# A change to a kernel

A Trainium2 kernel in raw Bass. Each change is traced through the code before it is run; then its result is given, and at the end why.

## The inputs

From the reference program:

~~~python
kernel_name = 'mk_hybrid_d1_jaxref_r8_982b76'
~~~

The reference program's inputs, by name, type and shape:

~~~text
L0_attn_a_x: float32 [4, 512, 128]
L0_attn_a_Wq: float32 [128, 128]
L0_attn_a_bq: float32 [128]
L0_attn_a_Wk: float32 [128, 128]
L0_attn_a_bk: float32 [128]
L0_attn_a_Wv: float32 [128, 128]
L0_attn_a_bv: float32 [128]
L0_attn_a_Wo: float32 [128, 128]
L0_attn_a_bo: float32 [128]
L0_attn_b_norm_g: float32 [128]
L0_attn_b_norm_b: float32 [128]
L0_attn_b_Wconcept: float32 [128, 128]
L0_attn_b_bconcept: float32 [128]
L0_attn_b_Wcg: float32 [128, 128]
L0_attn_b_bcg: float32 [128]
L0_attn_b_Wfg: float32 [64, 128]
L0_attn_b_bfg: float32 [64]
L0_attn_b_Wtg: float32 [1, 128]
L0_attn_b_btg: float32 [1]
L0_attn_b_Wband: float32 [4, 128]
L0_attn_b_bband: float32 [4]
L0_attn_b_Wsp: float32 [128, 128]
L0_attn_b_freq_importance: float32 [64]
L0_attn_b_log_decay: float32 [64]
L0_attn_b_frequencies: float32 [64]
L0_attn_b_dt: float32 [64]
L0_attn_b_Wgate: float32 [128, 128]
L0_attn_b_bgate: float32 [128]
L0_attn_b_Wfs: float32 [128, 128]
L0_attn_b_output_scale: float32 [1]
L0_attn_b_norm2_g: float32 [128]
L0_attn_b_norm2_b: float32 [128]
L0_attn_b_W1: float32 [512, 128]
L0_attn_b_b1: float32 [512]
L0_attn_b_W2: float32 [128, 512]
L0_attn_b_b2: float32 [128]
L0_ffn_W1: float32 [8, 512, 128]
L0_ffn_W2: float32 [8, 128, 512]
L0_ffn_Wr: float32 [8, 128]
~~~

## The kernel

This version passes the check below. Parts that the changes do not touch are left out, as marked.

~~~python
import math
from contextlib import ExitStack
import concourse.bass as bass
import numpy as np
from concourse import mybir
ALU = mybir.AluOpType
ACT = mybir.ActivationFunctionType
AX = mybir.AxisListType
F32 = mybir.dt.float32
BF16 = mybir.dt.bfloat16
I32 = mybir.dt.int32
U32 = mybir.dt.uint32
P = 128
B, S, D = 4, 512, 128
NT = B * S // P
TPB = S // P
# ... lines 17 to 45 left out
    def __init__(self, engine, semaphore, base=0):
        self.engine, self.semaphore, self.count, self.base = engine, semaphore, 0, base
# ... lines 48 to 56 left out
def phase_semaphores(nc, ctx, tag):
# ... lines 58 to 61 left out
    def sem(name):
        made.append(nc.alloc_semaphore(f"{tag}_{name}"))
# ... lines 64 to 66 left out
def bc(ap, n, at):
    shape = list(ap.shape)
    return ap.unsqueeze(at).to_broadcast(shape[:at] + [n] + shape[at:])
# ... lines 70 to 74 left out
def over_slot_tiles(engine, step, steps=NSLOT + 3, begin=0):
# ... lines 76 to 82 left out
class Router:
    def __init__(self, nc, ctx, c, mw, pads, xs_dram, s_weights):
        def sb(name, shape, dt=F32):
            return ctx.enter_context(nc.sbuf_tensor(f"r_{name}", shape, dt))
# ... lines 87 to 100 left out
        self.before = sb("before", [P, NT + 1, NE], BF16)
# ... lines 102 to 169 left out
    def highest(self, dve, g, src, k):
# ... lines 171 to 173 left out
        ch.link(dve.tensor_tensor(work, src[:, ts, :], bc(top, NE, 2), ALU.is_equal))
        ch.link(dve.tensor_tensor(work, work, bc(self.c["falling"][:, :], GT, 1), ALU.mult))
    def first_of(self, dve, g, k):
# ... lines 177 to 179 left out
        ch.link(dve.tensor_tensor(self.oh[:, k, ts, :], work, bc(first, NE, 2), ALU.is_equal))
    def choice(self, dve, g, part):
# ... lines 182 to 187 left out
        elif part == 1:
# ... lines 189 to 191 left out
        elif part == 2:
# ... lines 193 to 215 left out
    def slots(self, dve, g):
        ch, ts = self.chain, slice(g * GT, (g + 1) * GT)
        dve.wait_ge(self.s_rank, g + 1)
        ch.link(dve.tensor_tensor(self.pos[:, ts, :], self.rank_sums(g).rearrange("p (t e) -> p t e", e=NE),
                                  bc(self.c["region"][:, :], GT, 1), ALU.add))
# ... lines 221 to 225 left out
    def plan(self, dve, s):
# ... lines 227 to 244 left out
        ch.link(dve.tensor_tensor(passed, bc(self.tiles_upto[:, :], n, 1), bc(place, NE, 2), ALU.is_le))
        ch.did(dve.tensor_reduce(eid, passed, AX.X, ALU.add))
        ch.link(dve.tensor_tensor(passed_tiles, passed, bc(change[:, :], n, 1), ALU.mult))
# ... lines 248 to 291 left out
    def transposes(self, pe, g):
# ... lines 293 to 295 left out
        for t in range(GT):
            mm = pe.transpose(self.bank_t(g)[:, t * P:(t + 1) * P], self.rows[:, 0, GT * g + t, 0:D],
                              self.c["ident"][:, :])
# ... lines 299 to 348 left out
class Experts:
    SHAPES = {"xg": ([P, 4, ROW], F32), "xgT": ([P, 2, P], F32), "w1": ([P, 2, DFF], F32), "hT": ([P, 2, DFF], F32),
              "y": ([P, 4, D], F32), "target": ([P, 4], F32), "targeti": ([P, 4], U32), "ytok": ([P, 2, NT, D], F32)}
    def __init__(self, ps, x, c, mw, router, xs_dram, ys_dram, s_weights):
        self.ps, self.x, self.c, self.mw, self.router = ps, x, c, mw, router
        self.xs_dram, self.ys_dram, self.s_weights = xs_dram, ys_dram, s_weights
    def begin(self, sem, buffers, staged):
# ... lines 356 to 370 left out
        self.s_res = [[sem(f"results_loaded{k}_{g}") for g in range(NG)] for k in range(2)]
# ... lines 372 to 374 left out
    def psX(self):
        return self.ps[:, 0, 0:P]
    def psH(self, u):
        return self.ps[:, 2 + u % 2, :]
    def psY(self, u):
        return self.ps[:, 6 + u % 2, 0:D]
# ... lines 381 to 422 left out
    def tensor(self, pe, i, u):
        j = i
        if active(j):
# ... lines 426 to 430 left out
            pe.transpose(self.psX(), self.xg[:, u, 0:D], self.c["ident"][:, :]).then_inc(self.s_x, 1)
# ... lines 432 to 494 left out
def last_experts(nc, experts, out):
    with ExitStack() as ctx:
# ... lines 497 to 502 left out
        def _(dve):
# ... lines 504 to 506 left out
        def _(act):
# ... lines 508 to 511 left out
        def _(pe):
            over_slot_tiles(pe, lambda i, u: experts.tensor(pe, i, u))
        @block.sync
        def _(sp):
# ... lines 516 to 519 left out
        def _(pool):
# ... lines 521 to 532 left out
def attention(nc, ps, x, x_rows, c, consts, att, parts_dram, router, turns, experts, store, load_moe_weights, load_ssm_weights):
    with ExitStack() as ctx:
        def sb(name, shape, dt=F32):
            return ctx.enter_context(nc.sbuf_tensor(f"at_{name}", shape, dt))
# ... lines 537 to 571 left out
        s_pr, s_rot, s_v = sem("projected"), sem("rotated"), sem("values")
# ... lines 573 to 580 left out
        bankA = lambda k: ps[:, k % 3, :]
        bankB = lambda k: ps[:, 3 + k % 3, :]
        bankO, bankM = ps[:, 6, :], ps[:, 7, :]
        tail_bank = lambda b, r: ps[:, 4 + r % 2, :] if b == B - 1 else bankM
        router_bank = lambda g: bankM if g < NG - 2 else ps[:, 1, :]
# ... lines 586 to 603 left out
        PLACE = {(h, k): (n, S * bank + col) for n, ch in enumerate(B_CHUNKS) for h, k, bank, col in ch}
# ... lines 605 to 627 left out
        def _(pe):
            def transposed(b):
# ... lines 630 to 632 left out
                for t in range(TPB):
                    mm = pe.transpose(ps[:, b % 2, t * P:(t + 1) * P], xn[:, b % 2, t, :], c["ident"][:, :])
                mm.then_inc(s_t, 1)
            def project(b):
                pe.wait_ge(s_xc, b + 1)
                for m in range(4):
                    if b:
                        pe.wait_ge(s_rot, 4 * (b - 1) + m + 1)
                    pe.matmul(ps[:, 2 + m, :], w["wqk"][:, m * P:(m + 1) * P], xnT[:, b % 2, :],
                              start=True, stop=True).then_inc(s_pr, 1)
                if b >= 2:
                    pe.wait_ge(s_v, b - 1)
                for t in range(TPB):
                    mm = pe.matmul(ps[:, 6 + b % 2, t * P:(t + 1) * P], xnT[:, b % 2, t * P:(t + 1) * P],
                                   w["wv"][:, :], start=True, stop=True)
                mm.then_inc(s_pr, 1)
            def a_chunk(u, k):
                n, slot = NA * u + k, u % SLOTS
                if k == 0:
                    pe.wait_ge(s_hat[slot], 96 * (u // SLOTS + 1))
                if n >= 3:
                    pe.wait_ge(s_ar, n - 2)
                for h, t, col in A_CHUNKS[k]:
                    pe.matmul(bankA(n)[:, col:col + (t + 1) * P], hatq[0:MROW, slot, h, t * P:(t + 1) * P],
                              hatk[0:MROW, slot, h, 0:(t + 1) * P], start=True, stop=True)
                    mm = pe.matmul(bankA(n)[:, col + t * P:col + (t + 1) * P], c["ident_bf"][:, :],
                                   c["mask_q_bf"][:, :], start=False, stop=True, skip_group_check=True)
                mm.then_inc(s_a, 1)
            def b_chunk(u, k):
                n, slot = NB_ * u + k, u % SLOTS
                if k == 0:
                    pe.wait_ge(s_md, 16 * (u + 1))
                if n >= 3:
                    pe.wait_ge(s_e, n - 2)
                for h, t, bank, col in B_CHUNKS[k // 2]:
                    if bank == k % 2:
                        mm = pe.matmul(bankB(n)[:, col:col + WIDTH[t]], hatk[0:KROWS, slot, h, t * P:(t + 1) * P],
                                       hatq[0:KROWS, slot, h, t * P:S], start=True, stop=True)
                mm.then_inc(s_b, 1)
            def pv(u, t):
                b, g = u // GROUPS, u % GROUPS
                pe.wait_ge(s_e, NB_ * u + (8 if t < 2 else 10))
                pe.wait_ge(s_causal, 4 * u + t + 1)
                if t == 0:
                    if u:
                        pe.wait_ge(s_oc, u)
                    if g == 0:
                        pe.wait_ge(s_vx, b + 1)
                for h in range(HG):
                    chunk, col = PLACE[h, t]
                    mm = pe.matmul(bankO[32 * h:32 * h + 32, t * P:S], vext[:, t, HG * g + h, :],
                                   pt[:, u % 2, chunk, col:col + WIDTH[t]],
                                   start=(t == 0), stop=(t == TPB - 1), skip_group_check=True)
                if t == TPB - 1:
                    mm.then_inc(s_pv, 1)
            def max_rows(u):
                pe.wait_ge(s_mh, 2 * (u + 1))
                if u:
                    bank_m_read(("rows", u - 1))
                out = bankM.bitcast(BF16)
                for t in range(TPB):
                    mm = pe.transpose(out[0:2 * HG, t * P:(t + 1) * P],
                                      mh[:, t, :, :].rearrange("p i h -> p (i h)"), c["ident_bf"][:, :])
                mm.then_inc(s_mt, 1)
            def bank_m_read(use):
                what, n = use
                pe.wait_ge(*{"rows": (s_mc, n + 1), "tail": (s_tc, n + 1), "transposes": (router.s_tc, n + 1),
                             "logits": (router.s_lgc, n + 1), "ranks": (router.s_slot, n + 1)}[what])
            def tail(b, r):
                last, dst = b == B - 1, tail_bank(b, r)
                if r == 0:
                    pe.wait_ge(s_oc, GROUPS * (b + 1))
                if (b or r) and (not last or r >= 4):
                    pe.wait_ge(s_tc, 6 * b + r)
                elif r >= 2:
                    pe.wait_ge(s_tc, 6 * b + r - 1)
                if r == 5 and b == 0:
                    pe.wait_ge(s_wo, 32)
                for t in range(TPB):
                    to = dst[:, t * P:(t + 1) * P]
                    if r < 4:
                        mm = pe.transpose(to, oT(GROUPS * b + t)[:, r * P:(r + 1) * P], c["ident"][:, :])
                    elif r == 4:
                        mm = pe.transpose(to, on[:, t, :], c["ident"][:, :])
                    else:
                        mm = pe.matmul(to, onT[:, t * P:(t + 1) * P], w["wo"][:, :], start=True, stop=True)
                mm.then_inc(s_tt, 1)
# ... lines 720 to 725 stand in the diff
            for b in range(B):
# ... lines 727 to 732 stand in the diff
                for k in range(NA):
# ... lines 734 to 739 stand in the diff
            pe.wait_ge(s_rot, 4 * B)
            pe.wait_ge(s_ones, 16)
            used = ("rows", 0)
            for u in range(UNITS):
                for j in range(NA):
                    k = j // 2
                    if u + 2 < UNITS:
                        a_chunk(u + 2, j)
                    if j < NB_:
                        b_chunk(u, j)
                    if u and j in (2, 4, 6, 8):
                        pv(u - 1, k - 1)
                    if j == 4 and u + 1 < UNITS:
                        bank_m_read(used)
                        max_rows(u + 1)
                        used = ("rows", u + 1)
                    if j % 2 and (u, k) in TAIL:
                        bank_m_read(used)
                        b, r = TAIL[u, k]
                        tail(b, r)
                        used = ("tail", 6 * b + r)
                    if j % 2 and (u, k) in ROUTE_PE:
                        bank_m_read(used)
                        used = ROUTE_PE[u, k]
                        route(*used)
            def expert(i):
                experts.tensor(pe, i, i % 4)
            for t in range(TPB):
                pv(UNITS - 1, t)
            tail(B - 1, 0)
            tail(B - 1, 1)
            router.transposes(pe, 2)
            tail(B - 1, 2)
            tail(B - 1, 3)
            expert(0)
            router.logits(pe, 2)
            tail(B - 1, 4)
            expert(1)
            tail(B - 1, 5)
            expert(2)
            expert(3)
            router.ranks(pe, 2)
            expert(4)
            router.totals(pe, 1)
            expert(5)
            pe.wait_ge(router.s_off, 4)
            router.transposes(pe, 3)
            expert(6)
            router.logits(pe, 3)
            expert(7)
            expert(8)
            expert(9)
            router.ranks(pe, 3)
            expert(10)
            router.totals(pe, 2)
            over_slot_tiles(pe, lambda i, u: experts.tensor(pe, i, u), begin=11)
        @block.vector
        def _(dve):
            ch = Chain(dve, s_chain)
            def moments(b):
                dve.wait_ge(s_x[b], 16)
                for t in range(b * TPB, (b + 1) * TPB):
                    ch.did(dve.bn_stats(stats[:, t, :], x[:, t, :]))
                ch.settle()
                for t in range(b * TPB, (b + 1) * TPB):
                    dve.bn_aggr(mv[:, t, :], stats[:, t, :]).then_inc(s_mv, 1)
            def normalize(b):
                ts = slice(b * TPB, (b + 1) * TPB)
                dve.wait_ge(s_std, b + 1)
                ch.link(dve.reciprocal(rstd[:, ts], std[:, ts]))
                if b >= 2:
                    dve.wait_ge(s_t, b - 1)
                for t in range(TPB):
                    n = b * TPB + t
                    dve.tensor_scalar(xn[:, b % 2, t, :], x[:, n, :], mv[:, n, 0:1], rstd[:, n:n + 1],
                                      ALU.subtract, ALU.mult).then_inc(s_xn, 1)
            def rotate(b):
                for m in range(4):
                    dve.wait_ge(s_pr, 5 * b + m + 1)
                    if m % 2 == 0 and b:
                        dve.wait_ge(s_full, 2 * (b - 1) + m // 2 + 1)
                    dve.scalar_tensor_tensor(rot[:, m // 2, m % 2, :], ps[:, 2 + m, :], w["qk_bias"][:, m:m + 1],
                                             w["rotary"][:, m, :], ALU.add, ALU.mult).then_inc(s_rot, 1)
            def values(b):
                dve.wait_ge(s_pr, 5 * b + 5)
                dve.tensor_tensor(vall[:, b * TPB:(b + 1) * TPB, :],
                                  ps[:, 6 + b % 2, :].rearrange("p (t d) -> p t d", d=D),
                                  bc(w["bv"][:, :], TPB, 1), ALU.add).then_inc(s_v, 1)
# ... lines 828 to 835 left out
            def constants_bf():
# ... lines 837 to 840 left out
                for k in ("ident", "mask_q"):
                    dve.tensor_copy(c[k + "_bf"][:, :], c[k][:, :]).then_inc(s_bf, 1)
            def a_max(u, k):
# ... lines 844 to 848 left out
                h, t, _ = chunk[0]
# ... lines 850 to 863 left out
            def tail(b, r):
                bank = tail_bank(b, r)
                dve.wait_ge(s_tt, 6 * b + r + 1)
                if r < 4:
                    o = bank.rearrange("p (h c) -> p h c", c=32)
# ... lines 869 to 874 left out
                    dve.tensor_tensor(on[:, r, :].rearrange("p (h d) -> p h d", d=DH), o[:, :, 0:DH],
                                      bc(rden[:, :], DH, 2), ALU.mult).then_inc(s_tc, 1)
                elif r == 4:
                    dve.tensor_copy(onT[:, :], bank).then_inc(s_tc, 1)
                else:
                    dve.wait_ge(s_bo, b + 1)
                    xb = x[:, b * TPB:(b + 1) * TPB, :]
                    dve.tensor_tensor(xb, bank.rearrange("p (t d) -> p t d", d=D), xb, ALU.add).then_inc(s_tc, 1)
# ... lines 883 to 963 left out
        def _(act):
# ... lines 965 to 971 left out
            def copy_xnT(b):
# ... lines 973 to 975 left out
                act.activation(xnT[:, b % 2, :], ps[:, b % 2, :], ACT.Copy).then_inc(s_xc, 1)
# ... lines 977 to 996 left out
            def place_values(b):
                if b:
                    act.wait_ge(s_pv, GROUPS * b)
                else:
                    act.wait_ge(s_fill, 2)
                    act.wait_ge(s_v, B)
# ... lines 1003 to 1080 left out
        def _(pool):
            def sums(b):
                for k in range(2):
                    pool.wait_ge(s_rot, 4 * b + 2 * k + 2)
# ... lines 1085 to 1106 left out
            for b in range(B):
                xb = x[:, b * TPB:(b + 1) * TPB, :]
                pool.tensor_tensor(xb, xb, bc(w["bo"][:, :], TPB, 1), ALU.add).then_inc(s_bo, 1)
# ... lines 1110 to 1163 left out
        def _(sp):
# ... lines 1165 to 1167 left out
            def load_hats(u):
                b, g, slot = u // GROUPS, u % GROUPS, u % SLOTS
                of = lambda k, p: parts_dram[b, k, p].rearrange("(d h) t -> d h t", h=NH)[:, HG * g:HG * (g + 1), :]
                for i in range(3):
                    rows = slice(3 * i * DH, 3 * (i + 1) * DH)
                    sp.dma_start(hatq[rows, slot, :, :], bc(of(0, i), 3, 0)).then_inc(s_hat[slot], 16)
# ... lines 1174 to 1180 left out
            sp.dma_start(c["ident"][:, :], consts["ident"]).then_inc(s_ident, 16)
            for b in range(1, B):
                load_x(b)
            for k, v in consts.items():
                if k != "ident":
# ... lines 1186 to 1191 left out
            sp.dma_start(hatk[MROW:KROWS, :, :, :].rearrange("p s h t -> p (s h) t"),
                         bc(c["one_rows"][:, :], SLOTS * HG, 1)).then_inc(s_ones, 16)
# ... lines 1194 to 1265 left out
class Turns:
    EARLY = ("dt_row", "freq_row", "steps", "bias_rows", "fi_row", "fi_col", "log_decay")
    def __init__(self, nc, ctx, c, dram):
        def sb(name, shape, dt=F32):
            return ctx.enter_context(nc.sbuf_tensor(f"tu_{name}", shape, dt))
# ... lines 1271 to 1289 left out
    def angles(self, pool, part, temp, rows3):
# ... lines 1291 to 1316 left out
        elif part == 1:
# ... lines 1318 to 1320 left out
        elif part == 2:
            step = bc(self.w["steps"][:, :], NF, 2)
            across = lambda k: bc(row(k), TPB + 1, 1)
# ... lines 1324 to 1328 left out
        elif part == 3:
# ... lines 1330 to 1335 left out
        else:
            full, head, rest = self.w["bias_rows"][:, :], rows3[0], rows3[1]
            pick = lambda k: self.c["ident"][0:3, k:k + 1]
# ... lines 1339 to 1368 left out
def ssm(nc, ps, x, c, w, weights_loaded, tables_loaded, router, turns):
    with ExitStack() as ctx:
        def sb(name, shape, dt=F32):
            return ctx.enter_context(nc.sbuf_tensor(f"sm_{name}", shape, dt))
# ... lines 1373 to 1424 left out
        bankT = ps[:, 0, :]
        bankS = lambda i: ps[:, 1 + i % 3, 0:TOK]
        bankV = lambda b: ps[:, 4 + b % 2, :]
        bankB, bankW = ps[:, 6, :], ps[:, 7, :]
        bankK = lambda q: ps[:, (4, 6, 7, 5)[q], :]
        bankX = ps[:, 0, 0:256]
        bankU = lambda q, k: ps[:, 2 * (q % 2) + k, :]
        bankY = lambda b: ps[:, 4 + b, :]
        bankP = lambda b: ps[:, b % 2, :]
        bankH = lambda f: ps[:, 4 + f, :]
        bankL, bankO = ps[:, 2, :], ps[:, 3, :]
        router.begin(sem, x, lambda g: ps[:, 0, :], lambda g: ps[:, 1, :], lambda s: ps[:, 2, :])
# ... lines 1437 to 1441 left out
        def _(dve):
# ... lines 1443 to 1461 left out
            def turn_back(b):
# ... lines 1463 to 1467 left out
                for k, m in enumerate((m1, m2)):
                    dve.tensor_tensor(m, u, bc(fgcs[:, b % 2, k, :, :], 2, 2), ALU.mult).then_inc(s_m, 1)
# ... lines 1470 to 1478 left out
            def kernel_of(p):
                dve.wait_ge(s_pt, p + 1)
                by = bankW.rearrange("p (j h n) -> p j h n", j=TPB, h=2)
                for h in range(2):
                    b = 2 * p + h
                    dve.tensor_tensor(kk[:, :, b, :], by[:, :, h, :], bc(tg[:, tiles(b)], NF, 2),
# ... lines 1485 to 1516 left out
            def multiply(q):
# ... lines 1518 to 1522 left out
                twice = lambda a: bc(a.rearrange("p (b n) -> p b n", b=B), 2, 2)
# ... lines 1524 to 1633 left out
        def _(sp):
# ... lines 1635 to 1638 left out
        def _(pool):
# ... lines 1640 to 1665 left out
            def bias_x(b):
                pool.wait_ge(s_xh, TPB * (b + 1))
                xb = x[:, tiles(b), :]
                pool.tensor_tensor(xb, xb, bc(w["b2"][:, :], TPB, 1), ALU.add).then_inc(s_xb, 1)
# ... lines 1670 to 1713 left out
        def _(act):
# ... lines 1715 to 1751 left out
            for k in range(2):
                act.activation(chan[:, k, 0:S - 1], ps[:, k, 1:S], ACT.Copy).then_inc(s_cc, 1)
                act.activation(chan[:, k, S - 1:S], ps[:, 2, k * P:k * P + 1], ACT.Copy).then_inc(s_cc, 1)
# ... lines 1755 to 1771 left out
        def _(pe):
            pe.wait_ge(weights_loaded, 16 * (len(w) - 1))
            def transposed(b):
# ... lines 1775 to 1777 left out
                for t in range(TPB):
                    mm = pe.transpose(bankT[:, t * P:(t + 1) * P], xh[:, b % 2, t, :], c["ident"][:, :])
# ... lines 1780 to 1800 left out
            def powers(p):
# ... lines 1802 to 1804 left out
                for j in range(TPB):
                    mm = pe.transpose(bankW[:, j * P:(j + 1) * P], pw[:, j * P:(j + 1) * P], c["ident"][:, :])
# ... lines 1807 to 1815 left out
            def kernel_spectrum(q):
                n = LANES // 2
                if q < NQ - 1:
                    re, im = FOLDS[q]
                    pe.wait_ge(s_fk, (2, 6, 8)[q])
                    _, mm = pair(bankK(q)[:, 0:n], bankK(q)[:, n:2 * n], lambda k: table(3 * q + k), fk[:, re, :], fk[:, im, :])
# ... lines 1822 to 1858 left out
            def turns_by_channel():
                pe.wait_ge(s_mul, 4 * NQ)
                for k in range(2):
                    for j in range(TPB):
                        pe.transpose(ps[:, k, j * P:(j + 1) * P],
                                     trig[:, j, 2 * k:2 * k + 2, :].rearrange("p k n -> p (k n)"), c["ident"][:, :])
                    mm = pe.transpose(ps[:, 2, k * P:(k + 1) * P],
                                      trig[:, TPB, 2 * k:2 * k + 2, :].rearrange("p k n -> p (k n)"), c["ident"][:, :])
# ... lines 1867 to 1908 left out
            def transposed2(b):
# ... lines 1910 to 1912 left out
                for t in range(TPB):
                    mm = pe.transpose(bankL[:, t * P:(t + 1) * P], xh2[:, b * TPB + t, :], c["ident"][:, :])
# ... lines 1915 to 1960 left out
def constants():
# ... lines 1962 to 1964 left out
    return {
        "ident": np.eye(P, dtype=f),
# ... lines 1967 to 1977 left out
def place_constants(nc, ctx, dram):
    c = {k: ctx.enter_context(nc.sbuf_tensor(f"c_{k}", list(v.shape), F32)) for k, v in dram.items()}
    for name, shape, dt in (("eps", [P, 1], F32), ("minus_half", [P, 2, TPB], F32), ("one", [P, NE], F32),
                            ("ones_bf", [P, P], BF16), ("before_bf", [P, P], BF16), ("ident_bf", [P, P], BF16),
# ... lines 1982 to 2080 left out
def whole(nc, x_dram, out_dram, pads, consts, att, ssm_w, moe_w):
    whole_of = lambda t: t[tuple([slice(None)] * len(t.shape))]
    with ExitStack() as ctx:
        ps = ctx.enter_context(nc.psum_tensor("ps", [P, 8, S], F32))
# ... lines 2085 to 2109 left out
        experts = Experts(ps, x, c, mw, router, xs, ys, s_mw)
# ... lines 2111 to 2120 left out
        attention(nc, ps, x, x_rows, c, consts, att, parts, router, turns, experts, store, load_moe_weights, load_ssm_weights)
        ssm(nc, ps, x, c, sw, s_sw, s_tab, router, turns)
        last_experts(nc, experts, out_rows)
def kernel(**inputs):
# ... lines 2125 to 2129 left out
    for g, members in groups.items():
        aps[g] = {}
        for k, a in members.items():
            arrays[f"{g}_{k}_dram"] = a
            aps[g][k] = nc.dram_tensor(f"{g}_{k}_dram", a.shape, F32, kind="ExternalInput").ap()
# ... lines 2135 to 2142 left out
~~~

## The check

Each version is built for the chip and then run in the instruction-level simulator with its race detector on. The run must end, and the outputs must be finite and agree with the reference within bounds. A version can fail by a data race, a semaphore race, a deadlock, NaN or inf, wrong values, a read of memory that it has not written, or a refusal by the build. The simulator fills memory that was never written with NaN and refuses most reads of bytes that still belong to an earlier tile. The race detector takes semaphore waits and drains, with what follows from them, as order. Queue order serves between TensorE's matmuls and transposes, except in the row-tile case below; on another engine it does not order a compute instruction's write after an earlier compute instruction's read, whatever the distance. It also counts as data races, when nothing orders them, two engines on one PSUM bank and 32-partition quadrant, reads included; two matmuls from different row tiles of one tiling mode into one bank and quadrant; and two Pool instructions in which different Q7 cores both read or both write the same 16 partitions, the cores being counted from each operand's start partition. A wait on an engine's compute instruction covers its earlier compute instructions. Most reads of SBUF or PSUM bytes last written under another tensor's name are refused, padding included.

## Change 1, to the kernel above

~~~diff
--- before.py
+++ after.py
@@ -720,6 +720,10 @@
             def route(what, group):
                 {"transposes": router.transposes, "logits": router.logits, "ranks": router.ranks,
                  "totals": router.totals}[what](pe, group)
+            def unread(bank, n):
+                for _ in range(n):
+                    pe.matmul(ps[:, bank, :].rearrange("p (k n) -> p k n", n=P), c["ident"][:, :], bc(c["ident"][:, :], TPB, 1),
+                              start=True, stop=True)
             pe.wait_ge(s_ident, 16)
             transposed(0)
             pe.wait_ge(s_wqkv, 16 * len(WQKV))
@@ -727,6 +731,11 @@
                 if b + 1 < B:
                     transposed(b + 1)
                 project(b)
+                if b == 0:
+                    unread(7, 6)
+                if b == 1:
+                    pe.wait_ge(s_v, 1)
+                    unread(6, 6)
             pe.wait_ge(s_xc, B)
             pe.wait_ge(s_bf, 3)
             for u in range(2):
@@ -734,6 +743,12 @@
                     if (u, k) == (0, 2):
                         pe.wait_ge(s_rot, 4 * (B - 1) + 1)
                     a_chunk(u, k)
+                    if (u, k) == (0, 2):
+                        pe.wait_ge(s_rot, 4 * B)
+                        unread(5, 5)
+                    elif (u, k) > (0, 2):
+                        pe.matmul(ps[:, 5, :].rearrange("p (k n) -> p k n", n=P), c["ident_bf"][:, :],
+                                  bc(c["ident_bf"][:, :], TPB, 1), start=True, stop=True)
                     if (u, k) == (1, 1):
                         pe.wait_ge(s_v, B)
                         max_rows(0)
~~~

### Trace

1. The hunks, in order.
 - Hunk 1 defines `unread(bank, n)`: n matmuls into the whole of PSUM bank `bank`, stationary `c["ident"]`, moving `bc(c["ident"], TPB, 1)`, with start and stop set and no increment.
 - Hunk 2, in the project loop: after `project(0)`, `unread(7, 6)`; after `project(1)`, a wait `s_v >= 1` and then `unread(6, 6)`.
 - Hunk 3, in the first a_chunk loop: after chunk (0,2), a wait `s_rot >= 4 * B` and `unread(5, 5)`; after every later chunk, one bf16 matmul into bank 5 from `c["ident_bf"]`.

2. Are the operands legal? `ps` is `[P, 8, S]` F32 with S = 512, so one bank slice is `[128, 512]` and the rearrange with n = 128 gives `[128, 4, 128]`, 2 KiB per partition, exactly one bank. `bc(ident, 4, 1)` turns `[128, 128]` into `[128, 4, 128]` with a step of 0 in the middle dimension; the partition dimension keeps its step. The moving size is 512, the limit the Trainium skill gives for all dtypes. Output and moving shapes agree. Stationary and moving are both F32 in `unread`, and both BF16 in the loop matmul, since `ident_bf` is declared `[P, P], BF16`. TensorE writes fp32 PSUM. `bc`, `TPB` and `ps` are in scope. Each group opens and closes itself, so no group is left pending for `start=True` to disturb.

3. Are the ident tables written first? `pe.wait_ge(s_ident, 16)` stands before `transposed(0)`, hence before every `unread`. `pe.wait_ge(s_bf, 3)` stands before the `for u in range(2)` loop, and `a_chunk` itself already reads `c["ident_bf"]` there. The bf16 read comes after that.

4. Bank 7 after `project(0)`. Project writes banks 2 to 5 and `6 + b % 2`; for b = 0 that is bank 6. Transposes use banks 0 and 1. So bank 7 has had no printed user before this in the attention phase. The next user is `project(1)`, whose four matmuls write columns 0 to 511 of bank 7, each with `start=True`. These are TensorE after TensorE with K = 128 in both, so one row tile, and queue order serves. The reader, `values(1)`, waits `s_pr >= 5*1+5 = 10`, raised by the last of those matmuls, and that wait covers the earlier dummy writes. DVE sees project's data, not the identity.

5. Bank 6 after `project(1)`. Bank 6 holds the values of batch 0, which DVE reads in `values(0)` after `s_pr >= 5`. Could the dummy overwrite it or collide with the read? The new `pe.wait_ge(s_v, 1)` is met only by the increment on that `tensor_tensor`, so the read has ended. `project(2)` then waits `s_v >= 1` (b - 1), rewrites bank 6 completely, and `values(2)` waits `s_pr >= 15`. The data is fresh again.

6. Does the earlier `s_v` wait make a cycle? Formerly `s_v >= 1` was awaited inside `project(2)`, after its four q/k matmuls; now it precedes `transposed(3)` and all of `project(2)`. When PE stops there, `project(0)` and `project(1)` are issued, s_pr will reach 10, and transposes 0, 1 and 2 are issued. `values(0)` needs only `s_pr >= 5`. DVE work that could sit ahead of it: `rotate(0)` and `rotate(1)` need s_pr up to 9, and `s_full` for batch 0; `normalize(2)` and `normalize(3)` need s_t of 1 and 2. All of these can finish. Only a DVE order with `rotate(2)` (s_pr >= 11) before `values(0)` would lock. The DVE loop order is in the left-out lines, so nothing printed shows that; the printed lines give no cycle.

7. Bank 5 after chunk (0,2). Bank 5 is `2 + m` for m = 3, last written by `project(3)` and read by `rotate(3)`, whose fourth instruction raises s_rot to 16. The wait is `4 * B = 16`, so the read of bank 5 is over before `unread(5, 5)`. Was the existing wait of 13 enough? It would not have been, but the dummy sits behind the added one.

8. Can the wait for 16 hang there? The wait for 13 before chunk (0,2) already needs DVE inside `rotate(3)`. That function runs m = 0 to 3 with nothing between: m = 1..3 need s_pr of 17, 18 and 19, all raised by `project(3)`, already issued. For m = 2 it needs `s_full >= 2*2+1+1 = 6`. The increment of s_full is left out; Pool's `sums` waits on `4*b + 2*k + 2`, for b = 2, k = 1 that is s_rot >= 12, which precedes rotate(3). No a_chunk result is needed between the two counts in the printed lines, so PE is released.

9. The per-chunk matmuls from (0,3) to the end of u = 1. The chunks use `bankA`, banks 0 to 2; the DVE consumers of these chunks read those banks. `max_rows(0)` writes bank 7. No printed reader touches bank 5 in this stretch. The first later user is `b_chunk(0, 2)`, with n = 2, `3 + 2 % 3` = bank 5, a TensorE write after TensorE writes. Its reader waits on s_b, which comes after them.

10. Row tiles between the dummy and `b_chunk`. The dummy has K = 128, and `b_chunk` starts at partition 0 with KROWS rows, whose value is left out. `a_chunk` already mixes `hatq[0:MROW]` with the 128-row `ident_bf` matmul in one bank, and `project(3)` at K = 128 precedes `b_chunk` in banks 3 to 5. Both start at row 0, so they are not different row tiles of one mode.

11. Accumulation state. `b_chunk` uses `start=True`, which clears the bits of the bank and overwrites its own columns, so identity values left in bank 5 cannot be added. In banks 6 and 7, `project` starts each 128-column matmul with `start=True` too. The later `pv` in bank 6 comes after two further projections. No sum inherits the dummies.

12. Semaphores. No increment was added; the two waits are at-least waits on counters that only DVE raises in printed lines, so no other increment can satisfy them.

13. Weighing. The riskiest new access is `unread(6, 6)` over bank 6 while DVE may be reading batch 0's values; `pe.wait_ge(s_v, 1)` closes it, as `pe.wait_ge(s_rot, 4 * B)` closes bank 5. The remaining doubt is the unseen DVE order behind the earlier s_v wait. The forecast is a pass with unchanged outputs.

Verdict before the run: it passes the check (chance of passing: 90 in 100).

### Result

The version passed the check.

## Why change 1 passed

A near version failed with a data race:

~~~text
PsumBankConflict: PSUM bank conflict (core 0): DVE READ(ps) and the earlier PE WRITE(ps) both use PSUM bank 5, partitions 0-31, and nothing orders them: the earlier instruction is PE instruction #66 and engine DVE is only synchronized with PE instructions through #56.
Prior Instruction I-147 :  PE Matmult out=[dt.float32@ps_set+2560:[[4096, 128], [1, 512]]] in=[dt.bfloat16@c_ident_bf_set:[[128, 128], [0, 4], [1, 128]], dt.bfloat16@c_ident_bf_set:[[128, 128], [1, 128]]] start_tensor_calc=True stop_tensor_calc=True tile_size=(128, 128) tile_position=(0, 0) 
[cut]
~~~

From that version to this one:

~~~diff
--- before.py
+++ after.py
@@ -747,5 +747,5 @@
                         pe.wait_ge(s_rot, 4 * B)
                         unread(5, 5)
-                    elif (u, k) != (1, 10):
+                    elif (u, k) > (0, 2):
                         pe.matmul(ps[:, 5, :].rearrange("p (k n) -> p k n", n=P), c["ident_bf"][:, :],
                                   bc(c["ident_bf"][:, :], TPB, 1), start=True, stop=True)
~~~

The easiest place to break was bank 5, which `project(3)` fills for m = 3 and `rotate(3)` reads as `ps[:, 2 + m, :]`. That DVE read is over only when `s_rot` reaches 16. The new `pe.wait_ge(s_rot, 4 * B)` stands after chunk (0,2), ahead of `unread(5, 5)`. The older wait there, `4 * (B - 1) + 1` = 13, covers m = 0 only.

The wait helps only writes issued after it, so `elif (u, k) > (0, 2):` matters as much: it gives chunks (0,0) and (0,1) no dummy matmul. The near version's `!= (1, 10)` let both issue one before either wait. Its message names a bf16 `c_ident_bf` matmul at `ps_set+2560`, which is 5 × 512 and so bank 5, against a DVE read that nothing orders with it. The reader is likely `rotate(3)` at m = 3; the message does not name its line.

The rule comes from the message and from the Trainium skill's PSUM page: two engines on one bank and 32-partition quadrant need ordering. Bank 6 is kept right likewise by `pe.wait_ge(s_v, 1)`. Its removal was not run.

On a chip. No chip run of this version is shown, and a pass in the simulator leaves that open.

The trace in hindsight. The forecast was right. Step 7 decided it: bank 5 is free at `s_rot` 16, and 13 would not do. Step 9 starts the bf16 matmuls at (0,3), as the condition does, but does not spell out that (0,0) and (0,1) are skipped, which is the point where the near version failed. The last step ranked bank 6 first and bank 5 second.

Step 6 rested on the left-out DVE loop order, and steps 8 to 10 partly on left-out `s_full` increments, chunk readers and the value of KROWS. The pass settles in the simulator that the earlier `s_v` wait causes no deadlock and that the dummies leave the values within bounds.

To carry over. When extra matmuls are added to a PSUM bank that another engine still reads, check which loop trips issue them before the wait that covers the last read, and that the loop condition excludes those trips.
